# A change to a kernel

A Trainium2 kernel in Tile for eight cores. Each change is traced through the code before it is run; then its result is given, and at the end why.

## The inputs

From the reference program:

~~~python
kernel_name = 'mk_vit_tower_postln_d1_tok_img1024_r4_1ee1a2'
~~~

The reference program's inputs, by name, type and shape, before any split over the cores:

~~~text
x: bfloat16 [64, 3, 96, 96]
L0_tok_W: bfloat16 [256, 768]
L0_tok_b: bfloat16 [256]
L0_tok_cls_token: bfloat16 [1, 1, 256]
L0_tok_pos_enc: bfloat16 [1, 37, 256]
L0_attn_W_in: bfloat16 [1024, 256]
L0_attn_conv_w: bfloat16 [512, 1, 4]
L0_attn_conv_b: bfloat16 [512]
L0_attn_W_x: bfloat16 [33, 512]
L0_attn_W_dt: bfloat16 [512, 1]
L0_attn_b_dt: bfloat16 [512]
L0_attn_A_log: bfloat16 [512, 16]
L0_attn_D_param: bfloat16 [512]
L0_attn_W_out: bfloat16 [256, 512]
L0_ffn_gate_w: bfloat16 [32, 256]
L0_ffn_expert_gate: bfloat16 [32, 128, 256]
L0_ffn_expert_up: bfloat16 [32, 128, 256]
L0_ffn_expert_down: bfloat16 [32, 256, 128]
L0_ffn_shared_gate_w: bfloat16 [128, 256]
L0_ffn_shared_up_w: bfloat16 [128, 256]
L0_ffn_shared_down_w: bfloat16 [256, 128]
~~~

## The kernel

This version passes the check below.

~~~python
import concourse.bass as bass
import concourse.tile as tile
from concourse import mybir
F32 = mybir.dt.float32
F32R = mybir.dt.float32r
BF = mybir.dt.bfloat16
AF = mybir.ActivationFunctionType
OP = mybir.AluOpType
AX = mybir.AxisListType
NB, T = 8, 37
NT = NB * T
D, DI, S = 256, 512, 16
E, I = 32, 128
GROUPS = [(0, 4), (4, 8)]
NG = 4 * T
UNITS = [(0, 3), (3, 3), (6, 2), (8, 3), (11, 3), (14, 2)]
def input_shard_spec():
    return {"x": (("core_a", "core_b", "hbm"), None, None, None)}
def kernel(tc, ins, outs):
    nc = tc.nc
    ins = {k: v[tuple(slice(None) for _ in v.shape)] for k, v in ins.items()}
    out = outs[0][:, :, :]
    P = 128
    ctx = []
    def pool(**kw):
        cm = tc.tile_pool(**kw)
        p = cm.__enter__()
        ctx.append(cm)
        return p
    cst = pool(name="cst", bufs=1)
    drp = pool(name="drp", bufs=1, space=bass.MemoryType.DRAM)
    ps = pool(name="ps", bufs=2, space=bass.MemoryType.PSUM)
    psd = pool(name="psd", bufs=3, space=bass.MemoryType.PSUM)
    psy = pool(name="psy", bufs=2, space=bass.MemoryType.PSUM)
    psa = pool(name="psa", bufs=1, space=bass.MemoryType.PSUM)
    dap = pool(name="dap", bufs=1)
    fs = pool(name="fs", bufs=1)
    frc = tc.tile_pool(name="fr", bufs=1)
    fr = frc.__enter__()
    tags = {id(ps): "mm", id(psd): "dbu", id(psy): "y", id(psa): "acc"}
    rot = {"cyc": [ps, psd, psy, psd, ps, psd, psy, psa], "i": 0}
    def psum(shape, dt=F32, p=None):
        if p is None:
            p = rot["cyc"][rot["i"] % len(rot["cyc"])]
            rot["i"] += 1
        full = [128, 512] if dt == F32 else [128, 1024]
        tag = tags[id(p)]
        t = p.tile(full, dt, tag=tag, name=tag)
        n = 1
        for k in shape[1:]:
            n *= k
        v = t[0:shape[0], 0:n]
        if len(shape) == 3:
            v = v.rearrange("p (a b) -> p a b", b=shape[2])
        elif len(shape) == 4:
            v = v.rearrange("p (a b c) -> p a b c", b=shape[2], c=shape[3])
        return v
    mm = nc.tensor.matmul
    man = tc.manual_schedule()
    man.__enter__()
    x = ins["x"]
    idf = cst.tile([P, P], F32, name="idf")
    nc.vector.memset(idf[:], 0.0)
    nc.gpsimd.affine_select(out=idf[:], in_=idf[:], compare_op=OP.not_equal, fill=1.0, base=0,
                            pattern=[[-1, P]], channel_multiplier=1)
    xs = fr.tile([96, 3, 8, 96], BF, name="xs")
    for c in range(3):
        nc.sync.dma_start(out=xs[:, c].rearrange("p i w -> p (i w)"),
                          in_=x[:, c].rearrange("b (r i) w -> b r (i w)", i=8))
    cvr = fr.tile([P, 4, 4], BF, name="cvr")
    alog = fr.tile([P, 4, 16], BF, name="alog")
    wxs = fr.tile([33, 512], BF, name="wxs")
    sm = [fr.tile([P, 4], BF, name="sm%d" % j) for j in range(4)]
    def vec(n):
        a = ins[n]
        return a.rearrange("(k p) o -> p (k o)", p=P) if len(a.shape) == 2 else a.rearrange("(k p) -> p k", p=P)
    posb = fr.tile([97, 256], BF, name="posb")
    nc.vector.memset(posb[:], 0.0)
    with nc.allow_non_contiguous_dma("small per-channel vectors"):
        nc.scalar.dma_start(out=alog[:], in_=ins["L0_attn_A_log"].rearrange("(k p) s -> p k s", p=P))
        nc.gpsimd.dma_start(out=cvr[:], in_=ins["L0_attn_conv_w"].rearrange("(k p) o c -> p k (o c)", p=P))
        nc.gpsimd.dma_start(out=posb[0:37, :], in_=ins["L0_tok_pos_enc"][0])
        nc.gpsimd.dma_start(out=posb[64:65, :], in_=ins["L0_tok_b"].unsqueeze(0))
        nc.gpsimd.dma_start(out=posb[96:97, :], in_=ins["L0_tok_cls_token"][0])
        nc.gpsimd.dma_start(out=wxs[:], in_=ins["L0_attn_W_x"][:, :])
        nc.gpsimd.dma_start(out=sm[0][:], in_=vec("L0_attn_conv_b"))
        nc.gpsimd.dma_start(out=sm[1][:], in_=vec("L0_attn_W_dt"))
        nc.gpsimd.dma_start(out=sm[2][:], in_=vec("L0_attn_b_dt"))
        nc.gpsimd.dma_start(out=sm[3][:], in_=vec("L0_attn_D_param"))
    tokWT = fr.tile([P, 6, 256], BF, name="tokWT")
    winT = fr.tile([P, 2, 1024], BF, name="winT")
    woT = cst.tile([P, 4, 256], BF, name="woT")
    gwT = cst.tile([P, 2, 32], BF, name="gwT")
    nc.sync.dma_start_transpose(out=tokWT[:], in_=ins["L0_tok_W"][:, :])
    nc.sync.dma_start_transpose(out=winT[:], in_=ins["L0_attn_W_in"][:, :])
    nc.sync.dma_start_transpose(out=woT[:], in_=ins["L0_attn_W_out"][:, :])
    nc.sync.dma_start_transpose(out=gwT[:], in_=ins["L0_ffn_gate_w"][:, :])
    wgT = cst.tile([P, 2, 33, 128], BF, name="wgT")
    wuT = cst.tile([P, 2, 33, 128], BF, name="wuT")
    wdT = cst.tile([P, 33, 256], BF, name="wdT")
    EC = 4
    wjobs = []
    for e0 in range(0, E, EC):
        for w, n in ((wgT, "L0_ffn_expert_gate"), (wuT, "L0_ffn_expert_up")):
            wjobs.append((w[:, :, e0:e0 + EC, :].rearrange("p k e i -> p k (e i)"),
                          ins[n][e0:e0 + EC].rearrange("e i d -> (e i) d")))
        wjobs.append((wdT[:, e0:e0 + EC, :].rearrange("p e d -> p (e d)").unsqueeze(1),
                      ins["L0_ffn_expert_down"][e0:e0 + EC].rearrange("e d i -> (e d) i")))
    wjobs.append((wgT[:, :, 32, :], ins["L0_ffn_shared_gate_w"][:, :]))
    wjobs.append((wuT[:, :, 32, :], ins["L0_ffn_shared_up_w"][:, :]))
    wjobs.append((wdT[:, 32:33, :], ins["L0_ffn_shared_down_w"][:, :]))
    def wload(k):
        for _ in range(k):
            o_, i_ = wjobs.pop(0)
            nc.sync.dma_start_transpose(out=o_, in_=i_)
    wload(8)
    nhalf = cst.tile([P, 2], F32, name="nhalf")
    nc.gpsimd.memset(nhalf[:], -0.5)
    zb = fr.tile([P, 512], BF, name="zb")
    nc.vector.memset(zb[:], 0.0)
    pwm = psum([P, 512], F32, psa)
    def warm(n, cols=512):
        for _ in range(n):
            mm(pwm[:, 0:cols], lhsT=zb[:, 0:P], rhs=zb[:, 0:cols], start=True, stop=True, skip_group_check=True)
    warm(7)
    idb = cst.tile([P, P], BF, name="idb")
    nc.vector.tensor_copy(idb[:], idf[:])
    xdh = fr.tile([P, 2, 8, 40], BF, name="xdh")
    xdl = fr.tile([P, 2, 8, 40], BF, name="xdl")
    for t_ in (xdh, xdl):
        nc.vector.memset(t_[:].rearrange("p a b t -> p (a b) t")[:, :, 0:3], 0.0)
    oh = fr.tile([97, 8, 37], BF, name="oh")
    nc.vector.memset(oh[:], 0.0)
    nc.vector.tensor_copy(oh[0:37], idb[0:37, 0:37].unsqueeze(1).to_broadcast([37, 8, 37]))
    nc.vector.memset(oh[64:65, :, 1:37], 1.0)
    nc.vector.memset(oh[96:97, :, 0:1], 1.0)
    wxBC = fr.tile([P, 4, P], BF, name="wxBC")
    nc.vector.memset(wxBC[:], 0.0)
    A = cst.tile([P, 4, 16], F32, name="A")
    nc.scalar.activation(A[:], alog[:], AF.Exp)
    dmy = fr.tile([P, 2], F32, name="dmy")
    dA0 = [dap.tile([P, 1, 8, NG], F32, tag="dS", name="dS", bufs=2) for _ in range(2)]
    dAJ = {(dt, hf): dap.tile([P, 2, 8, NG], F32, tag="dJ", name="dJ", bufs=4) for dt in (1, 2) for hf in range(2)}
    for t_ in dA0 + list(dAJ.values()):
        nc.gpsimd.memset(t_[:].rearrange("p g s n -> p (g s n)").rearrange("p (x t) -> p x t", t=T)[:, :, 0:1], 0.0)
    maskT = fs.tile([111, 37, 16], BF, name="maskT")
    nc.gpsimd.memset(maskT[:], 0.0)
    for k in range(3):
        nc.gpsimd.affine_select(out=maskT[:], in_=maskT[:], compare_op=OP.not_equal, fill=1.0, base=-37 * k,
                                pattern=[[-1, 37], [0, 16]], channel_multiplier=1)
    xT = fr.tile([P, 6, 48, 6], BF, name="xT")
    xr = fr.tile([96, 3, 6, 8, 16], BF, name="xr")
    cv = fr.tile([P, 4, 4], F32, name="cv")
    dconv = fr.tile([P, 8, P], BF, name="dconv")
    for c in range(3):
        nc.vector.tensor_copy(xr[:, c], xs[:, c].rearrange("p i (n j) -> p n i j", j=16))
    nc.vector.tensor_copy(cv[:], cvr[:])
    for c in range(3):
        pt = psum([P, 6, 96], BF)
        for nw in range(6):
            nc.tensor.transpose(pt[:, nw, :], xr[:, c, nw].rearrange("p i j -> p (i j)"), idb[0:96, 0:96])
        src = pt.rearrange("p n (m q) -> p q m n", q=2)
        nc.scalar.copy(xT[:, 2 * c], src[:, 0])
        nc.vector.tensor_copy(xT[:, 2 * c + 1], src[:, 1])
    nc.scalar.activation(dmy[:], idf[:, 0:2], AF.Silu)
    h0h = cst.tile([P, 2, NT], BF, name="h0h")
    h0l = cst.tile([P, 2, NT], BF, name="h0l")
    for k in range(0, 8):
        nc.vector.tensor_scalar(dconv[:, k, :], idb[:], cv[:, k // 4, k % 4:k % 4 + 1], None, op0=OP.mult)
    for m in range(2):
        ph = psum([P, 8, 37])
        mm(ph, lhsT=posb[:, m * 128:(m + 1) * 128], rhs=oh[:], start=True, stop=False)
        for f in range(6):
            mm(ph[:, :, 1:37], lhsT=tokWT[:, f, m * 128:(m + 1) * 128],
               rhs=xT[:, f].rearrange("p (b h) w -> p b (h w)", b=8), start=False, stop=(f == 5))
        phf = ph.rearrange("p b t -> p (b t)")
        nc.scalar.copy(h0h[:, m], phf)
        nc.vector.tensor_tensor(h0l[:, m], phf, h0h[:, m], op=OP.subtract)
    warm(2)
    def inproj(ms, pools=(None,) * 4):
        pf = [psum([P, 8, 37], F32, pools[i]) for i in range(len(ms))]
        for i_, hh in enumerate((h0h, h0l)):
            for k in range(2):
                for p_, m in zip(pf, ms):
                    mm(p_.rearrange("p b t -> p (b t)"), lhsT=winT[:, k, m * 128:(m + 1) * 128], rhs=hh[:, k],
                       start=(i_ == 0 and k == 0), stop=(i_ == 1 and k == 1))
        return pf
    u = fs.tile([P, 4, NT], F32, name="u")
    uh = cst.tile([P, 4, NT], BF, name="uh")
    ul = cst.tile([P, 4, NT], BF, name="ul")
    smf = cst.tile([P, 4, 4], F32, name="smf")
    pwx = psum([P, 4, 34], BF)
    for k in range(4):
        nc.tensor.transpose(pwx[:, k, 0:33], wxs[:, k * 128:(k + 1) * 128], idb[0:33, 0:33])
    wxT = fr.tile([P, 4, P], BF, name="wxT")
    nc.vector.tensor_copy(wxT[:], pwx[:, :, 0:1].to_broadcast([P, 4, P]))
    nc.vector.tensor_copy(wxBC[:, :, 0:16], pwx[:, :, 1:17])
    nc.vector.tensor_copy(wxBC[:, :, 32:48], pwx[:, :, 17:33])
    p0_, p3_ = inproj([0, 3])
    p1_, p2_ = inproj([1, 2])
    xc = fr.tile([P, 2, 8, 37], F32, name="xc")
    tp = fr.tile([P, 3, 8, 37], F32, name="tp")
    def split(dt, p_):
        nc.scalar.copy(xdh[:, dt, :, 3:40], p_)
        nc.vector.tensor_tensor(xdl[:, dt, :, 3:40], p_, xdh[:, dt, :, 3:40], op=OP.subtract)
    def tap3(k):
        if k == 3:
            nc.vector.tensor_scalar(xc[:, 1], p3_, cv[:, 3, 3:4], None, op0=OP.mult)
        else:
            o_ = xc[:, 1, :, 3 - k:37]
            nc.vector.scalar_tensor_tensor(o_, p3_[:, :, 0:34 + k], cv[:, 3, k:k + 1], o_, op0=OP.mult, op1=OP.add)
    def tap2(k):
        o_ = xc[:, 0] if k == 3 else tp[:, k, :, 3 - k:37]
        nc.scalar.activation(o_, p2_[:, :, 0:34 + k], AF.Copy, scale=cv[:, 2, k:k + 1])
        if k < 3:
            nc.gpsimd.tensor_tensor(xc[:, 0, :, 3 - k:37], xc[:, 0, :, 3 - k:37], o_, op=OP.add)
    split(0, p0_)
    tap3(3)
    tap3(2)
    split(1, p1_)
    tap3(1)
    tap3(0)
    for j in range(4):
        nc.gpsimd.tensor_copy(smf[:, :, j], sm[j][:])
    nc.gpsimd.tensor_scalar(A[:], A[:], -1.0, None, op0=OP.mult)
    pBC = psum([P, NT], F32, psa)
    pdt = psum([P, NT], F32, psy)
    def usplit(dt, src):
        nc.scalar.activation(u[:, dt], src.rearrange("p b t -> p (b t)"), AF.Silu, bias=smf[:, dt, 0:1])
        nc.vector.tensor_copy(uh[:, dt], u[:, dt])
        nc.vector.tensor_tensor(ul[:, dt], u[:, dt], uh[:, dt], op=OP.subtract)
    def conv(dt):
        pc = psum([P, 8, 37], F32, (psd, ps)[dt % 2])
        n = 0
        for xx in (xdh, xdl):
            for k in range(4):
                mm(pc, lhsT=dconv[:, dt * 4 + k, :], rhs=xx[:, dt, :, k:k + 37], start=(n == 0), stop=(n == 7))
                n += 1
        return pc
    def xproj(k, first=False, last=False):
        for i_, uu in enumerate((uh, ul)):
            mm(pBC, lhsT=wxBC[:, k], rhs=uu[:, k], start=(first and i_ == 0), stop=(last and i_ == 1))
            mm(pdt, lhsT=wxT[:, k], rhs=uu[:, k], start=(first and i_ == 0), stop=(last and i_ == 1))
    tap2(3)
    tap2(2)
    pc0 = conv(0)
    pc1 = conv(1)
    usplit(0, pc0)
    tap2(1)
    tap2(0)
    usplit(3, xc[:, 1])
    usplit(1, pc1)
    usplit(2, xc[:, 0])
    xproj(0, True)
    xproj(3)
    xproj(1)
    xproj(2, False, True)
    pzs = inproj([4, 5], (ps, ps))
    nc.scalar.activation(dmy[:], idf[:, 0:2], AF.Softplus)
    delta = cst.tile([P, 4, NT], F32, name="delta")
    CS = fr.tile([48, NT], F32, name="CS")
    BS = fr.tile([16, 8, 3, 37], BF, name="BS")
    pB = pBC[0:16, :].rearrange("p (b t) -> p b t", b=8)
    nc.vector.tensor_copy(BS[:, :, 0, :], pB)
    nc.vector.tensor_tensor(BS[:, :, 2, :], pB, BS[:, :, 0, :], op=OP.subtract)
    nc.vector.tensor_copy(BS[:, :, 1, :], BS[:, :, 0, :])
    nc.scalar.activation(delta[:, 0], pdt, AF.Softplus, bias=smf[:, 0, 2:3], scale=smf[:, 0, 1:2])
    nc.scalar.copy(CS[32:48, :], pBC[32:48, :])
    cdr = drp.tile([16, NT], F32, name="cdr")
    nc.sync.dma_start(out=cdr[:, :], in_=CS[32:48, :])
    Cb = cst.tile([P, 16, NT], F32, name="Cb")
    for s0, s1 in ((0, 2), (2, 6), (6, 11), (11, 16)):
        nc.sync.dma_start(out=Cb[:, s0:s1].rearrange("p s n -> p (s n)"),
                          in_=cdr[s0:s1, :].rearrange("s n -> (s n)").partition_broadcast(P))
    wload(len(wjobs))
    for dt in range(1, 4):
        nc.scalar.activation(delta[:, dt], pdt, AF.Softplus, bias=smf[:, dt, 2:3], scale=smf[:, dt, 1:2])
    pzs += inproj([6], (psy,))
    pBT = psum([111, 8, 16], BF, psd)
    for b in range(8):
        nc.tensor.transpose(pBT[:, b, :], BS[:, b].rearrange("p k t -> p (k t)"), idb[0:16, 0:16])
    pzs += inproj([7], (psa,))
    BT = fs.tile([111, 8, 16], BF, name="BT")
    bd = cst.tile([111, 8, 37, 16], BF, name="bd")
    def mkbd(eng, b):
        eng.tensor_tensor(bd[:, b], maskT[:], BT[:, b].unsqueeze(1).to_broadcast([111, 37, 16]), op=OP.mult)
    duSs = {}
    duT = cst.tile([111, 4, 8, P], BF, name="duT")
    def du_split(dt, e1, e2, e3):
        du = fs.tile([P, NT], F32, tag="du", name="du", bufs=1)
        d3 = du[:].rearrange("p (b t) -> p b t", b=8)
        duS = duSs[dt] = fs.tile([P, 8, 3, 37], BF, tag="duS", name="duS", bufs=1)
        e1.tensor_tensor(du[:], delta[:, dt], u[:, dt], op=OP.mult)
        e1.tensor_copy(duS[:, :, 0, :], d3)
        e2.tensor_tensor(duS[:, :, 1, :], d3, duS[:, :, 0, :], op=OP.subtract)
        e3.tensor_copy(duS[:, :, 2, :], duS[:, :, 0, :])
    pduT = {}
    def du_tr(dt, p=None):
        pT = pduT[dt] = psum([111, 8, 128], BF, p)
        for b in range(8):
            nc.tensor.transpose(pT[:, b, :], duSs[dt][:, b].rearrange("p k t -> p (k t)"), idb[:])
    def du_cp(dt):
        if dt < 2:
            nc.vector.tensor_copy(duT[:, dt], pduT[dt])
        else:
            nc.scalar.copy(duT[:, dt], pduT[dt])
    dD = cst.tile([P, 4, P], BF, name="dD")
    for dt in range(4):
        nc.gpsimd.tensor_scalar(dD[:, dt, :], idb[:], smf[:, dt, 3:4], None, op0=OP.mult)
    du_split(0, nc.vector, nc.vector, nc.vector)
    nc.vector.tensor_copy(BT[:], pBT)
    mkbd(nc.gpsimd, 3)
    mkbd(nc.vector, 0)
    du_tr(0, psd)
    mkbd(nc.vector, 1)
    du_cp(0)
    mkbd(nc.vector, 2)
    rot["cyc"] = [ps]
    def expg(dt, hf, g=None):
        d4 = delta[:, dt].rearrange("p (g b t) -> p g b t", g=2, t=T)[:, :, :, 1:37]
        t_ = dA0[hf] if dt == 0 else dAJ[dt, hf]
        v = t_[:].rearrange("p g s (b t) -> p g s b t", t=T)
        for s in range(8):
            sc_ = A[:, dt, hf * 8 + s:hf * 8 + s + 1]
            if g is not None:
                nc.scalar.activation(v[:, 0 if dt == 0 else g, s, :, 1:37], d4[:, g], AF.Exp, scale=sc_)
            else:
                nc.scalar.activation(v[:, :, s, :, 1:37], d4, AF.Exp, scale=sc_)
    def dAv(g, dt, s0, ns):
        hf, so = divmod(s0, 8)
        t_ = dA0[hf][:, 0] if dt == 0 else dAJ[dt, hf][:, g]
        return t_[:, so:so + ns].rearrange("p s n -> p (s n)")
    sz = cst.tile([P, 4, NT], F32, name="sz")
    for hf in range(2):
        expg(0, hf, 0)
        for dt in (2 * hf, 2 * hf + 1):
            nc.scalar.activation(sz[:, dt], pzs[dt].rearrange("p b t -> p (b t)"), AF.Tanh, scale=0.5)
    expg(1, 0)
    expg(1, 1)
    yzs = {}
    for g, (b0, b1) in enumerate(GROUPS):
        n = (b1 - b0) * T
        yzs[g] = (cst.tile([P, 4, n], BF, name="yh%d" % g), cst.tile([P, 4, n], BF, name="yl%d" % g))
    units = []
    for g, (b0, b1) in enumerate(GROUPS):
        units += [(g, dt, s0, ns) for dt in range(4) for s0, ns in UNITS]
    N0 = sum(1 for u_ in units if u_[0] == 0)
    N = len(units)
    def scan_all(hooks):
        pds, hcs, pys, pend, late = {}, {}, {}, [], []
        def dbu(i):
            g, dt, s0, ns = units[i]
            b0, b1 = GROUPS[g]
            nb = b1 - b0
            pd = psum([P, ns, nb, T], F32, psd)
            for b in range(nb):
                mm(pd[:, :, b, :], lhsT=duT[:, dt, b0 + b], rhs=bd[:, b0 + b, :, s0:s0 + ns].rearrange("p t s -> p s t"),
                   start=True, stop=True)
            pds[i] = pd
        def fold(eng, i):
            hc, k = hcs[i]
            eng.tensor_tensor(hc[:, 0], hc[:, 0], hc[:, k - 1], op=OP.add)
            hcs[i] = (hc, k - 1)
        def ysum(i, i_now):
            g, dt, s0, ns = units[i]
            b0, b1 = GROUPS[g]
            n = (b1 - b0) * T
            if s0 == 0:
                py = pys[g, dt] = pys[g, dt] if (g, dt) in pys else psum([P, n], F32, psy)
                for i_, uu in enumerate((uh, ul)):
                    mm(py, lhsT=dD[:, dt], rhs=uu[:, dt, b0 * T:b1 * T], start=(i_ == 0), stop=False)
            py = pys[g, dt]
            hc, k = hcs.pop(i)
            last = s0 + ns == S
            for s in range(k):
                mm(py, lhsT=idf[:], rhs=hc[:, s], start=False, stop=(last and s == k - 1))
            if last:
                def fin_():
                    yh, yl = yzs[g]
                    yz = wk.tile([P, n], F32, tag="yz", name="yz", bufs=1)
                    nc.vector.scalar_tensor_tensor(yz[:], py, 0.5, sz[:, dt, b0 * T:b1 * T], op0=OP.mult, op1=OP.mult)
                    if g == 0 or dt == 3:
                        nc.vector.tensor_copy(yh[:, dt], yz[:])
                        nc.vector.tensor_tensor(yl[:, dt], yz[:], yh[:, dt], op=OP.subtract)
                    else:
                        nc.scalar.copy(yh[:, dt], yz[:])
                        late.append(lambda: nc.vector.tensor_tensor(yl[:, dt], yz[:], yh[:, dt], op=OP.subtract))
                pend.append((i_now + (2 if i_now < N - 1 else 0), fin_))
        LAG = 3
        dbu(0)
        dbu(1)
        dbu(2)
        py = psum([P, 512], F32, psy)
        for _ in range(12):
            mm(py, lhsT=idb[:], rhs=h0h[:].rearrange("p a n -> p (a n)")[:, 0:512], start=True, stop=True,
               skip_group_check=True)
        pys[0, 0] = py[:, 0:NG]
        for i in range(N + LAG + 2):
            if 0 < i < N - 2:
                dbu(i + 2)
            if i < N:
                g, dt, s0, ns = units[i]
                b0, b1 = GROUPS[g]
                n = (b1 - b0) * T
                h = wk.tile([P, 444], F32, tag="h", name="h", bufs=3)
                nc.vector.tensor_tensor_scan(
                    h[:, 0:ns * n], dAv(g, dt, s0, ns),
                    pds.pop(i).rearrange("p s b t -> p (s b t)"), 0.0, op0=OP.mult, op1=OP.add)
                if i >= 16 and i % 8 >= 4:
                    r = i % 4
                    hcf = (u, delta)[r // 2][:].rearrange("p a n -> p (a n)")[:, (r % 2) * 444:(r % 2) * 444 + 444]
                else:
                    hcf = wk.tile([P, 444], F32, tag="hc", name="hc", bufs=4)
                hc = hcf[:, 0:ns * n].rearrange("p (s n) -> p s n", n=n)
                (nc.vector if i in (N - 3, N - 1) else nc.gpsimd).tensor_tensor(hc, h[:, 0:ns * n].rearrange("p (s n) -> p s n", n=n),
                                        Cb[:, s0:s0 + ns, b0 * T:b1 * T], op=OP.mult)
                hcs[i] = (hc, ns)
                if g == 1 and s0 in (3, 6, 14) and i < N - 3:
                    fold(nc.gpsimd, i)
            while late:
                late.pop(0)()
            while pend and pend[0][0] <= i:
                pend.pop(0)[1]()
            if 0 <= i - LAG < N:
                ysum(i - LAG, i)
            for f in hooks.get(i, ()):
                f()
            yield
    frc.__exit__(None, None, None)
    dap2 = pool(name="dap2", bufs=1, reuse_waits="tile")
    wk = pool(name="wk", bufs=2, reuse_waits="tile")
    for hf in range(2):
        dAJ[3, hf] = t_ = dap2.tile([P, 2, 8, NG], F32, tag="dJ", name="dJ", bufs=2)
        nc.gpsimd.memset(t_[:].rearrange("p g s n -> p (g s n)").rearrange("p (x t) -> p x t", t=T)[:, :, 0:1], 0.0)
    def mksz(dt):
        nc.vector.scalar_tensor_tensor(sz[:, dt], sz[:, dt], 1.0, pzs[dt].rearrange("p b t -> p (b t)"),
                                       op0=OP.add, op1=OP.mult)
    def step(gen, k=1):
        for _ in range(k):
            if next(gen, "end") == "end":
                return False
        return True
    V, G = nc.vector, nc.gpsimd
    hooks = {
        0: [lambda: du_split(1, V, V, V)],
        1: [lambda: mksz(0), lambda: mksz(1)],
        2: [lambda: du_tr(1, ps)],
        3: [lambda: du_cp(1), lambda: mksz(2), lambda: mksz(3)],
        6: [lambda: du_split(2, V, V, V)],
        5: [lambda: mkbd(G, 4)],
        8: [lambda: du_tr(2, ps), lambda: du_cp(2), lambda: expg(2, 0), lambda: expg(2, 1), lambda: mkbd(G, 5)],
        11: [lambda: du_split(3, V, V, V)],
        13: [lambda: du_tr(3, ps), lambda: du_cp(3), lambda: expg(3, 0, 0), lambda: expg(3, 1, 0),
             lambda: expg(0, 0, 1), lambda: expg(0, 1, 1), lambda: expg(3, 0, 1), lambda: expg(3, 1, 1)],
        16: [lambda: mkbd(V, 6), lambda: step(p0)],
        19: [lambda: mkbd(V, 7)],
        23: [lambda: step(p0)],
        47: [lambda: step(p1)],
        48: [lambda: step(p1)],
    }
    st, hbl, hbl2, accs, ogs = {}, {}, {}, {}, {}
    def post(g, prot):
        b0, b1 = GROUPS[g]
        n = (b1 - b0) * T
        npair = (b1 - b0) // 2
        yh, yl = yzs[g]
        save = None
        h1 = wk.tile([P, npair, 256], F32, tag="h1", name="h1", bufs=1)[0:74]
        hb = wk.tile([P, 2, n], BF, tag="hb%d" % g, name="hb", bufs=1)
        hl = wk.tile([P, 2, n], BF, tag="hl%d" % g, name="hl", bufs=1)
        hbl[g] = (hb, hl)
        mv = wk.tile([74, npair, 2], F32, tag="mv", name="mv", bufs=1)
        rs = wk.tile([74, npair], F32, tag="rs", name="rs", bufs=1)
        pA, pB_ = prot
        po2 = psum([74, npair, 256], F32, pA)
        pos = [po2[:, pr] for pr in range(npair)]
        def W(pr, ks):
            c0 = b0 * T + pr * 74
            po = pos[pr]
            if 0 in ks:
                for k in range(2):
                    for hh in (h0h, h0l):
                        mm(po[:, k * 128:(k + 1) * 128], lhsT=hh[:, k, c0:c0 + 74], rhs=idb[:],
                           start=(pr != 1 and k == 0 and hh is h0h), stop=False, skip_group_check=True)
            for k in ks:
                for yy in (yh, yl):
                    mm(po, lhsT=yy[:, k, pr * 74:(pr + 1) * 74], rhs=woT[:, k], start=False,
                       stop=(k == 3 and yy is yl), skip_group_check=True)
        for pr in range(npair):
            W(pr, (0, 1))
        yield
        for pr in range(npair):
            W(pr, (2,))
        yield
        for pr in range(npair):
            W(pr, (3,))
        pts = psum([P, npair, 2, 74], F32, pB_)
        yield
        for pr in range(npair):
            bs = wk.tile([74, 6], F32, tag="bs", name="bs")
            nc.vector.bn_stats(bs[:], pos[pr])
            nc.vector.bn_aggr(mv[:, pr], bs[:])
        nc.vector.tensor_scalar(mv[:, :, 1], mv[:, :, 1], 1e-5, None, op0=OP.add)
        nc.vector.tensor_scalar(mv[:, :, 0], mv[:, :, 0], -1.0, None, op0=OP.mult)
        yield
        nc.gpsimd.tensor_tensor(rs[:], mv[:, :, 1], nhalf[0:74, 0:1].to_broadcast([74, npair]), op=OP.pow)
        nc.gpsimd.tensor_tensor(mv[:, :, 0], mv[:, :, 0], rs[:], op=OP.mult)
        yield
        for pr in range(npair):
            nc.scalar.activation(h1[:, pr], pos[pr], AF.Identity, bias=mv[:, pr, 0:1], scale=rs[:, pr:pr + 1])
        yield
        if g == 0:
            yield
        for pr in range(npair):
            for k in range(2):
                nc.tensor.transpose(pts[:, pr, k, :], h1[:, pr, k * 128:(k + 1) * 128], idf[0:74, 0:74])
        yield
        hv = [t_[:].rearrange("p k (r t) -> p r k t", r=npair) for t_ in (hb, hl)]
        nc.scalar.copy(hv[0], pts)
        if g == 0:
            yield
        nc.vector.tensor_tensor(hv[1], pts, hv[0], op=OP.subtract)
        hbl2[g] = True
        yield
        if g == 0:
            yield
        pl = psum([74, npair, 32], F32, pB_)
        for pr in range(npair):
            sl = slice(pr * 74, (pr + 1) * 74)
            for k in range(2):
                for i_, hh in enumerate((hb, hl)):
                    mm(pl[:, pr], lhsT=hh[:, k, sl], rhs=gwT[:, k], start=(k == 0 and i_ == 0), stop=(k == 1 and i_ == 1))
        yield
        lg = wk.tile([74, npair, 32], F32, tag="lg", name="lg", bufs=1)
        sc = wk.tile([74, npair, 32], F32, tag="sc", name="sc", bufs=1)
        nc.vector.tensor_scalar(lg[:], pl, 1e-30, None, op0=OP.add)
        nc.scalar.activation(sc[:], lg[:], AF.Silu)
        rl = wk.tile([74, npair, 32], F32, tag="rl", name="rl", bufs=1)
        nc.vector.reciprocal(rl[:], lg[:])
        yield
        nc.vector.tensor_tensor(sc[:], sc[:], rl[:], op=OP.mult)
        gs = wk.tile([74, npair, 8], F32, tag="gs", name="gs", bufs=1)
        nc.vector.tensor_reduce(gs[:], sc[:].rearrange("p r (g e) -> p r g e", e=4), axis=AX.X, op=OP.add)
        g8 = wk.tile([74, npair, 8], F32, tag="g8", name="g8", bufs=1)
        gm = wk.tile([74, npair, 8], F32, tag="gm", name="gm", bufs=1)
        for pr in range(npair):
            nc.vector.max(g8[:, pr], gs[:, pr])
        yield
        nc.vector.tensor_tensor(gm[:], gs[:], g8[:, :, 3:4].to_broadcast([74, npair, 8]), op=OP.is_ge)
        ms = wk.tile([74, npair, 32], F32, tag="ms", name="ms", bufs=1)
        nc.vector.tensor_tensor(ms[:].rearrange("p r (g e) -> p r g e", e=4), sc[:].rearrange("p r (g e) -> p r g e", e=4),
                                gm[:].unsqueeze(3).to_broadcast([74, npair, 8, 4]), op=OP.mult)
        t8 = wk.tile([74, npair, 8], F32, tag="t8", name="t8", bufs=1)
        rp = wk.tile([74, npair, 32], F32, tag="rl", name="rp", bufs=1)
        for pr in range(npair):
            nc.vector.max(t8[:, pr], ms[:, pr])
        yield
        sw = wk.tile([74, npair], F32, tag="sw", name="sw", bufs=1)
        nc.vector.tensor_reduce(sw[:], t8[:], axis=AX.X, op=OP.add)
        for pr in range(npair):
            nc.vector.match_replace(rp[:, pr], t8[:, pr], ms[:, pr], 0.0)
        nc.vector.tensor_scalar(sw[:], sw[:], 1e-12, None, op0=OP.max)
        nc.vector.tensor_tensor(ms[:], ms[:], rp[:], op=OP.subtract)
        nc.vector.reciprocal(sw[:], sw[:])
        yield
        cb = wk.tile([74, npair, 32], BF, tag="cb", name="cb", bufs=1)
        nc.vector.tensor_tensor(cb[:], ms[:], sw[:].unsqueeze(2).to_broadcast([74, npair, 32]), op=OP.mult)
        if g == 0:
            yield
        pcT = psum([32, npair, 74], BF, pB_)
        for pr in range(npair):
            nc.tensor.transpose(pcT[:, pr, :], cb[:, pr], idb[0:74, 0:74])
        yield
        cT = wk.tile([32, n], BF, tag="cT", name="cT", bufs=1)
        nc.vector.tensor_copy(cT[:], pcT.rearrange("p r t -> p (r t)"))
        cdw = drp.tile([32, n], BF, name="cdw%d" % g)
        nc.sync.dma_start(out=cdw[:, :], in_=cT[:])
        wbt = dap.tile([P, 32, n], BF, tag="dJ", name="wbt%d" % g, bufs=4)
        for e0 in range(0, 32, 8):
            nc.sync.dma_start(
                out=wbt[:, e0:e0 + 8].rearrange("p e n -> p (e n)"),
                in_=cdw[e0:e0 + 8, :].rearrange("e n -> (e n)").partition_broadcast(P))
        st[g] = (hb, hl, wbt)
        yield
    def moe_units(g, lead):
        b0, b1 = GROUPS[g]
        n = (b1 - b0) * T
        step = 512 // n
        hb, hl = hbl[g]
        def nextp():
            c_ = mcyc["pools"]
            mcyc["i"] += 1
            return c_[mcyc["i"] % len(c_)]
        order = [32] + list(range(32))
        units = [order[i:i + step] for i in range(0, 33, step)]
        hus = {}
        def gu(i):
            es = units[i]
            ne = len(es)
            pg = psum([P, ne, n], F32, nextp())
            pu = psum([P, ne, n], F32, nextp())
            for w, pp in ((wgT, pg), (wuT, pu)):
                for i_, e in enumerate(es):
                    for k in range(2):
                        mm(pp[:, i_], lhsT=w[:, k, e], rhs=hb[:, k], start=(k == 0), stop=(k == 1))
            sg = wk.tile([P, step, n], BF, tag="sg", name="sg", bufs=2)
            nc.scalar.activation(sg[:, 0:ne], pg, AF.Silu)
            if i < 10:
                if i == 0:
                    hus["t"] = dap.tile([P, 10, step, n], BF, tag="dJ", name="hu%d" % g, bufs=4)
                hu = hus["t"][:, i]
            else:
                hu = wk.tile([P, step, n], BF, tag="hu", name="hu", bufs=1)[:]
            if g == 0 and i < 3:
                nc.scalar.copy(hu[:, 0:ne], pu)
                pu = hu[:, 0:ne]
            yield
            nc.vector.tensor_tensor(hu[:, 0:ne], pu, sg[:, 0:ne], op=OP.mult)
            hus[i] = hu
        def down(i):
            es = units[i]
            ne = len(es)
            hu = hus.pop(i)
            wbt = st[g][2]
            o = 1 if es[0] == 32 else 0
            nc.vector.tensor_tensor(hu[:, o:ne], hu[:, o:ne], wbt[:, es[o]:es[o] + ne - o], op=OP.mult)
            yield
            for i_, e in enumerate(es):
                for m in range(2):
                    mm(hus["acc"][:, m], lhsT=wdT[:, e, m * 128:(m + 1) * 128], rhs=hu[:, i_], start=False,
                       stop=(i == len(units) - 1), skip_group_check=True)
        nu = len(units)
        d = [down(i) for i in range(nu)]
        nd = {"wb": 0, "mm": 0}
        def more(kind):
            if nd[kind] < nu:
                if kind == "wb" and nd[kind] == 0:
                    accinit()
                next(d[nd[kind]], None)
                nd[kind] += 1
        def accinit():
            t_ = hus["acc"] = psum([P, 2, n], F32, psa)
            for m in range(2):
                mm(t_[:, m], lhsT=idb[:], rhs=hb[:, m], start=(m == 0), stop=False, skip_group_check=True)
                mm(t_[:, m], lhsT=idb[:], rhs=hl[:, m], start=False, stop=False, skip_group_check=True)
        pg_ = None
        for i in range(nu):
            g_ = gu(i)
            next(g_)
            if i >= lead:
                more("wb")
            yield
            if pg_ is not None:
                next(pg_, None)
            pg_ = g_
            if i > lead:
                more("mm")
            yield
        next(pg_, None)
        gd[g] = True
        more("wb")
        more("wb")
        while nd["mm"] < nu:
            more("wb")
            more("mm")
            yield
        accs[g] = hus["acc"]
    def final(g):
        b0, b1 = GROUPS[g]
        n = (b1 - b0) * T
        npair = (b1 - b0) // 2
        acc = accs[g]
        ao = wk.tile([P, 2, 256], F32, tag="h1", name="ao", bufs=1)[:, :, 0:n]
        sp = g == 1
        for pr in range(npair if sp else 1):
            sl = slice(pr * 74, (pr + 1) * 74) if sp else slice(0, n)
            nc.scalar.copy(ao[:, :, sl], acc[:, :, sl])
        yield
        og = wk.tile([74, npair, 256], BF, tag="og%d" % g, name="og", bufs=1)
        mv = wk.tile([74, npair, 2], F32, tag="mv2", name="mv", bufs=1)
        rs = wk.tile([74, npair], F32, tag="rs2", name="rs2", bufs=1)
        if sp:
            pt = [psum([74, 256], F32, psy) for pr in range(npair)]
        else:
            pt2 = psum([74, npair, 256], F32, psy)
            pt = [pt2[:, pr] for pr in range(npair)]
        for pr in range(npair):
            for k in range(2):
                nc.tensor.transpose(pt[pr][:, k * 128:(k + 1) * 128], ao[:, k, pr * 74:(pr + 1) * 74], idf[:])
        yield
        for pr in range(npair):
            bs = wk.tile([74, 6], F32, tag="bs", name="bs")
            nc.vector.bn_stats(bs[:], pt[pr])
            nc.vector.bn_aggr(mv[:, pr], bs[:])
            nc.vector.tensor_scalar(mv[:, pr, 1:2], mv[:, pr, 1:2], 1e-5, None, op0=OP.add)
            if sp:
                nc.gpsimd.tensor_tensor(rs[:, pr:pr + 1], mv[:, pr, 1:2], nhalf[0:74, 0:1], op=OP.pow)
        yield
        if not sp:
            nc.gpsimd.tensor_tensor(rs[:], mv[:, :, 1], nhalf[0:74, 0:1].to_broadcast([74, npair]), op=OP.pow)
        yield
        yield
        for pr in range(npair):
            nc.vector.tensor_scalar(og[:, pr], pt[pr], mv[:, pr, 0:1], rs[:, pr:pr + 1], op0=OP.subtract, op1=OP.mult)
            yield
        ogs[g] = og
    mcyc = {"pools": [ps], "i": 0}
    gd = {}
    p0, p1 = post(0, (psa, ps)), post(1, (psy, psy))
    m0, m1 = moe_units(0, 7), moe_units(1, 11)
    n0 = 0
    for i, _ in enumerate(scan_all(hooks)):
        if i >= N0 + 4:
            step(p0)
        if i < N - 3 and 0 in hbl2 and n0 < 10:
            step(m0)
            n0 += 1
    mcyc["pools"] = [ps, psd, psd, ps, psd]
    f0, n1 = final(0), 0
    ov = out.rearrange("(r b2 bb) t d -> b2 (bb t) r d", r=8, bb=2)
    ev = [dap2.tile([74, 2, 8, 256], BF, tag="dJ", name="ev%d" % i, bufs=2) for i in range(2)]
    with tc.collective(replica_groups=[list(range(8))], shared_outs=[e[:] for e in ev], sems=4) as cc:
        incs = []
        def send(g):
            for pr in range(2):
                incs.append(cc.remote_dma_broadcast_einops(ev[g][:, pr], ogs[g][:, pr], remote_sem=cc.sems[len(incs)],
                                                           repeat="R p f -> S p R f"))
        while step(p1):
            if 1 not in hbl2:
                step(m0, 2)
            else:
                step(m0)
                if n1 < 22 and 0 in gd:
                    step(m1, 2)
                    n1 += 2
        while 0 not in accs:
            step(m0)
        while step(f0):
            step(m1, 2)
        send(0)
        while step(m1):
            pass
        for _ in final(1):
            pass
        send(1)
        for i in range(4):
            cc.wait_inc(cc.sems[i], incs[i], acquire=[ev[i // 2][:, i % 2]])
            (nc.sync, nc.scalar)[i % 2].dma_start(out=ov[i], in_=ev[i // 2][:, i % 2])
    man.__exit__(None, None, None)
    for cm in reversed(ctx):
        cm.__exit__(None, None, None)
~~~

## The check

Each version is built for the chip and then run in the instruction-level simulator with its race detector on. The run must end, and the outputs must be finite and agree with the reference within bounds. A version can fail by a data race, a semaphore race, a deadlock, NaN or inf, wrong values, a read of memory that it has not written, or a refusal by the build. The simulator fills memory that was never written with NaN and refuses most reads of bytes that still belong to an earlier tile. Tile gives a tile its slot at its first write; tiles of one tag take their slots in the order in which the code first writes them, while other ready work may be reordered; a deadlock over slots is found when the kernel is built.

## Change 1, to the kernel above

~~~diff
--- before.py
+++ after.py
@@ -387,6 +387,7 @@
                         late.append(lambda: nc.vector.tensor_tensor(yl[:, dt], yz[:], yh[:, dt], op=OP.subtract))
                 pend.append((i_now + (2 if i_now < N - 1 else 0), fin_))
         LAG = 3
+        nxt = [0]
         dbu(0)
         dbu(1)
         dbu(2)
@@ -421,8 +422,9 @@
                 late.pop(0)()
             while pend and pend[0][0] <= i:
                 pend.pop(0)[1]()
-            if 0 <= i - LAG < N:
-                ysum(i - LAG, i)
+            while nxt[0] <= min(i - (LAG + 1 if 26 <= i < N - 2 else LAG), N - 1):
+                ysum(nxt[0], i)
+                nxt[0] += 1
             for f in hooks.get(i, ()):
                 f()
             yield
~~~

### Trace

1. Hunk 1 adds `nxt = [0]`, a Python counter that touches no memory. Hunk 2 replaces the one call `ysum(i - LAG, i)` per trip by a loop up to `min(i - (LAG + 1 if 26 <= i < N - 2 else LAG), N - 1)`. It moves the matmuls into `py` (tag "y", pool psy, 2 bufs), the reads of the `hc` buffers, and, through `pend`, the trip at which `fin_` writes `yh`, `yl` and frees `py`. No shape or semaphore is written by hand.

2. Loop by hand. `units` has 2 × 4 × 6 = 48 entries, so N = 48 and N0 = 24.
   - i=0..2: the bound is negative, nothing runs. i=3: `ysum(0)`. i=25: `ysum(22)`, nxt=23.
   - i=26: bound 22, nothing. i=27: `ysum(23)`. i=28: `ysum(24)`. i=45: `ysum(41)`.
   - i=46: bound 43, `ysum(42)` and `ysum(43)`. i=47: 44. i=50: 47, the last. i=51, 52: bound 47, nothing.

   Every unit is summed once and in order. No sum is lost.

3. Do the `hc` buffers survive one trip longer? From i=16, units with i%8 in 4..7 use four pieces of 444 columns in `u` and `delta`, and the others use the four "hc" slots. Each place then returns after 8 trips. Unit 24 is written at i=24 and read at i=28; its slot is next written at i=32. The matmuls that read it are traced before that write. `fold` for g=1 runs at the write's own trip, ahead of `ysum`. This closes by `if i >= 16 and i % 8 >= 4:`.

4. Do the two "y" slots suffice? A `py` is taken at s0 == 0. For g=1 dt=2, unit 36 takes it at i=40, and its last unit 41 is summed at i=45 with `fin_` due at 47. For dt=3, unit 42 takes the other slot at i=46; the dt=1 tile there was read out by `fin_` at i=41 (unit 35 summed at 39). `post(1, (psy, psy))` takes `po2` in the hook of i=47, and `while pend and pend[0][0] <= i:` runs ahead of hooks in that trip, so dt=2's reader is already traced. No slot cycle appears.

5. Does the g=1 consumer see its inputs? Hook 47 does `W(pr, (0, 1))`; dt=1's `fin_` ran at 41 and its `late` subtraction at 42. Hook 48 does `W(pr, (2,))`: dt=2's `fin_` runs at 47 and its `late` at 48, in `while late:` ahead of the hooks. It holds, with no trip to spare. For dt=3, unit 47 is summed at i=50 with `fin_` due at 50 and run at 51, as before the change.

6. Does the g=0 consumer see its inputs? `step(p0)` in hook 16 runs `W(pr, (0, 1))`, hook 23 runs `W(pr, (2,))`, and the third step runs `W(pr, (3,))`. The third step comes from `if i >= N0 + 4: step(p0)`, that is after the yield of i=28.
   Unit 23 ends g=0 dt=3. Before the change it was summed at i=26 and `pend.append((i_now + (2 if i_now < N - 1 else 0), fin_))` made `fin_` due at 28, inside the scan trip ahead of that yield. Now it is summed at i=27, so `fin_` is due at 29. At i=28 the test `pend[0][0] <= i` is 29 <= 28, false.
   So `mm(po, lhsT=yy[:, k, pr * 74:(pr + 1) * 74], ...)` with k=3 is traced while `yh[:, 3]` and `yl[:, 3]` of group 0 have no writer.

7. Could Tile put the write first anyway? Dependencies follow the order of tracing, and the later `nc.vector.tensor_copy(yh[:, dt], yz[:])` becomes a write after a read, ordered behind the matmul. So there is no race, and no cycle either: `fin_` needs only `py` and `sz`.

8. What do those bytes hold? `yzs[g]` are tiles of pool `cst`, bufs=1, each with its own name "yh0" or "yl0". They took their slot at the dt=0 write, and nothing else shares it. The tile is live with dt 0..2 written, so this is not an earlier tile's data that would be refused. The dt=3 quarter was never written, and the simulator fills it with NaN.

9. Where does it go? The NaN is `lhsT` in a contraction over 128 partitions, accumulated with `start=False` into `po2`. All 74 rows of both pairs become NaN, then `bn_stats`, `mv`, `h1` and the routing follow.

10. Ranking: one fault, certain on every schedule, since program order itself puts the read first. Buffer rotation, PSUM slots and the tail close. The root is a never-written read, but its bytes sit in a live tile filled with NaN, so it should first show as NaN in `po2` at the third step of `post(0)`. A report as an unwritten read is the next most likely form.

Verdict before the run: it produces NaN or inf (chance of passing: 3 in 100).

### Result

The version read memory that it had not written, or went out of bounds.

~~~text
concourse.bass_interp.WorkerFailure: Worker process crashed during simulation: 1 (exit code 1), 2 (exit code 1), 3 (exit code 1), 4 (exit code 1), 5 (exit code 1), 6 (exit code 1), 7 (exit code 1), 8 (exit code 1)
Worker 1 raised RuntimeError: Attempt to read data for sbuf tensor yh0_524 (id: 63) accessed memory that's uninitialized
(The other workers' errors are in this exception's `raised`, and on stderr.)
~~~

## Trying a fix

Step 6 found it: `yh0_524` is group 0's `yh`, and its dt=3 quarter is read before `fin_` writes it. The start 26 of the window delays unit 23. A repair must sum unit 23 at i=26; starting at 27 keeps the longer lag for group 1.

~~~diff
--- before.py
+++ after.py
@@ -423,5 +423,5 @@
             while pend and pend[0][0] <= i:
                 pend.pop(0)[1]()
-            while nxt[0] <= min(i - (LAG + 1 if 26 <= i < N - 2 else LAG), N - 1):
+            while nxt[0] <= min(i - (LAG + 1 if 27 <= i < N - 2 else LAG), N - 1):
                 ysum(nxt[0], i)
                 nxt[0] += 1
~~~

At i=26 the bound is 23, so `fin_` is due at 28 and writes `yh` and `yl` before the third step of `post(0)`. At i=27 nothing is summed, and unit 24 still follows at i=28. The "y" slots and "hc" buffers therefore turn over as steps 3 and 4 traced. The thinnest place left is dt=2 of group 1, whose `late` subtraction at 48 precedes hook 48. A second hidden fault looks unlikely. Chance of passing: 95 in 100.

The patched version passed the check.

The pass confirms that summing unit 23 at i=26 clears the refused read. The patched version was not run on a chip. The patch cures the fault; it gives up the longer lag of unit 23 only.

"A repair must sum unit 23 at i=26" is too strong: by the code, moving the third `step(p0)` one trip later would also put the write before the read (not run). "The thinnest place left is dt=2 of group 1" overlooks that `fin_` of unit 23, in trip 28, has no trip to spare either.

## Why change 1 failed

The deciding rule, from the code and the message: dependencies follow the order in which the code writes the accesses, so a read placed before its only write, in a slot that nothing else shares, finds bytes nobody wrote, and the simulator refuses it for this matmul. Before the change, the lag of three trips and the two trips that `pend` adds put the write in trip 28, just ahead of the third `step(p0)` after that trip's yield. A chip would be harmed: by the code, the matmul would multiply leftover SBUF bytes into group 0's result (not run).

The trace in hindsight. The cause was found, but its first symptom was not. Step 6 decided it. Recounted, the summing trips, the buffer return of 8 trips, the "y" slots and the group 1 deadlines in steps 2 to 5 hold.

Step 10 is false in "it should first show as NaN in `po2`": the run stopped at the read of `yh0` itself, which the step had ranked second. Step 9's spread of NaN was therefore not reached. The patched version keeps the longer lag from trip 27, so its pass supports steps 3 to 5 in the simulator. The patched run showed no second fault.

To carry over. When a software-pipelined loop gains a trip of lag, recompute the trip at which each deferred write is issued and compare it with every consumer pinned to a fixed trip number, such as a hook or an `i >= N0 + 4` test.
